# A change to a kernel

A Trainium2 kernel in raw Bass. Each change is traced through the code before it is run; then its result is given, and at the end why.

## The inputs

The reference program's inputs, by name, type and shape:

~~~text
x: float32 [16, 512, 512]
ctx_768: float32 [16, 512, 384]
L0_xattn_W_text: float32 [512, 512]
L0_xattn_b_text: float32 [512]
L0_xattn_W_audio: float32 [384, 512]
L0_xattn_b_audio: float32 [512]
L0_xattn_W_out: float32 [512, 512]
L0_xattn_b_out: float32 [512]
L0_xattn_g1: float32 [512]
L0_xattn_beta1: float32 [512]
L0_xattn_g2: float32 [512]
L0_xattn_beta2: float32 [512]
L0_xattn_g_out: float32 [512]
L0_xattn_beta_out: float32 [512]
~~~

## The kernel

This version passes the check below. Parts that the changes do not touch are left out, as marked.

~~~python
import concourse.bass as bass
from concourse import mybir
from contextlib import ExitStack
def cross_attention(nc, x_rows, x_cols, ctx_rows, ctx_cols, w_text, b_text, b_text_col, w_audio, w_audio_t, b_audio, b_audio_col,
                    w_out, b_out, g1, beta1, g2, beta2, g_out, beta_out, out):
    f32 = mybir.dt.float32
    f32r = mybir.dt.float32r
    ALU = mybir.AluOpType
    ACT = mybir.ActivationFunctionType
    AX = mybir.AxisListType
    P = 128
    BATCHES, _, ROWS_H = x_rows.shape
    H = w_out.shape[1]
    D = w_audio.shape[0]
    T = ROWS_H // H
    L = T * P
    KH = H // P
    KD = D // P
    assert T == 4 and KH == 4 and L == 512
    SCALE = float(H) ** -0.5
    EPS = 1e-5
    DMA = 16
    def done(b, per_batch, i):
        return b * per_batch + (i + 1)
    ctx = ExitStack()
    with ctx:
        def sb(name, shape, dt=f32):
            return ctx.enter_context(nc.sbuf_tensor(name, shape, dt))
        def sem(name):
            return ctx.enter_context(nc.semaphore(name))
        wt_hi, wt_lo = sb("wt_hi", [P, KH, H], f32r), sb("wt_lo", [P, KH, H], f32r)
        wa_hi, wa_lo = sb("wa_hi", [P, KD, H], f32r), sb("wa_lo", [P, KD, H], f32r)
# ... lines 33 to 36 left out
        G1, BETA1, G2, BETA2, BA, BT = range(6)
        bias_cols = sb("bias_cols", [P, 2, KH])
        ident = sb("ident", [P, P])
        ones = sb("ones", [P, P], f32r)
        consts = sb("consts", [P, 4, T])
        MINUS_HALF, EPSILON, ZERO, ONE = range(4)
        w_mean = sb("w_mean", [P, KD + KH + 2])
        xT_in, cT_in = sb("xT_in", [P, KH, L]), sb("cT_in", [P, KD, L])
        c_in = sb("c_in", [P, T, D])
        y = sb("y", [P, T, H])
        xT_hi, xT_lo = sb("xT_hi", [P, KH, L], f32r), sb("xT_lo", [P, KH, L], f32r)
        cT_hi, cT_lo = sb("cT_hi", [P, KD, L], f32r), sb("cT_lo", [P, KD, L], f32r)
        c_hi, c_lo = sb("c_hi", [P, T, D], f32r), sb("c_lo", [P, T, D], f32r)
        q_raw, k_raw = sb("q_raw", [P, KH, L]), sb("k_raw", [P, KH, L])
        work = sb("work", [P, T, L])
        squares = sb("squares", [P, KH, L])
        total_hi, total_lo = sb("total_hi", [P, L], f32r), sb("total_lo", [P, L], f32r)
        q_rstd, k_rstd = sb("q_rstd", [P, L]), sb("k_rstd", [P, L])
        qT_hi, qT_lo = sb("qT_hi", [P, KH, L], f32r), sb("qT_lo", [P, KH, L], f32r)
        kT_hi, kT_lo = sb("kT_hi", [P, KH, L], f32r), sb("kT_lo", [P, KH, L], f32r)
        pT_hi, pT_lo = sb("pT_hi", [P, T, L], f32r), sb("pT_lo", [P, T, L], f32r)
# ... lines 58 to 63 left out
        bank = [ctx.enter_context(nc.psum_tensor(f"bank{i}", [P, 512], f32)) for i in range(8)]
        A, B = bank[0:4], bank[4:8]
# ... lines 66 to 77 left out
        s_const = sem("constants_made")
# ... lines 79 to 89 left out
        s_chi, s_clo = sem("c_hi_made"), sem("c_lo_made")
        s_xres = sem("x_plus_res")
        class Side:
            def __init__(self, name, inT, in_hi, in_lo, w_hi, w_lo, chunks, raw, rstd, hi, lo, bias, g, beta):
                self.inT, self.in_hi, self.in_lo, self.w_hi, self.w_lo = inT, in_hi, in_lo, w_hi, w_lo
                self.chunks, self.raw, self.rstd, self.hi, self.lo = chunks, raw, rstd, hi, lo
                self.bias, self.g, self.beta = bias, g, beta
                self.product_made = sem(name + "_product")
                self.biased = sem(name + "_biased")
                self.squared = sem(name + "_squared")
                self.added = sem(name + "_squares_added")
                self.total_hi, self.total_lo = sem(name + "_total_hi"), sem(name + "_total_lo")
                self.summed = sem(name + "_summed")
                self.var_made = sem(name + "_var")
                self.rstd_made = sem(name + "_rstd")
                self.normed = sem(name + "_normed")
                self.affine = sem(name + "_affine")
                self.hi_made, self.lo_made = sem(name + "_hi"), sem(name + "_lo")
        audio = Side("audio", cT_in, cT_hi, cT_lo, wa_hi, wa_lo, KD, k_raw, k_rstd, kT_hi, kT_lo, 0, G2, BETA2)
        text = Side("text", xT_in, xT_hi, xT_lo, wt_hi, wt_lo, KH, q_raw, q_rstd, qT_hi, qT_lo, 1, G1, BETA1)
        s_smm, s_smax, s_sbias, s_exp = (
            sem("scores_product"), sem("scores_max"), sem("scores_bias"), sem("exp_made"))
        s_pinv = sem("p_inv_made")
        s_ptr, s_phi, s_plo = sem("pT_in_psum"), sem("pT_hi_made"), sem("pT_lo_made")
        s_pcmm, s_pchi, s_pclo = sem("p_ctx_product"), sem("pcT_hi_made"), sem("pcT_lo_made")
# ... lines 115 to 121 left out
        def _(sp):
            def load_xT(b):
                sp.dma_start(xT_in[:, :, :], x_cols[b, :, :]
                             .rearrange("p (c l) -> p c l", c=KH)).then_inc(s_xTin, DMA)
            def load_cT(b):
                sp.dma_start(cT_in[:, :, :], ctx_cols[b, :, :]
                             .rearrange("p (c l) -> p c l", c=KD)).then_inc(s_cTin, DMA)
            def load_c(b):
                sp.dma_start(c_in[:, :, :], ctx_rows[b, :, :]
                             .rearrange("p (t d) -> p t d", t=T)).then_inc(s_cin, DMA)
            def load_x(b):
                sp.dma_start(y[:, :, :], x_rows[b, :, :]
                             .rearrange("p (t h) -> p t h", t=T)).then_inc(s_xin, DMA)
            for inp, src, w, w_src, landed, w_landed, chunks in (
                    (cT_in, ctx_cols, wa_in, w_audio, s_cT0, s_wa, KD),
                    (xT_in, x_cols, wt_in, w_text, s_xT0, s_wt, KH)):
                for c in range(chunks):
                    sp.dma_start(w[:, c, :], w_src[c * P:(c + 1) * P, :]).then_inc(w_landed[c], DMA)
                    sp.dma_start(inp[:, c, :], src[0, :, c * L:(c + 1) * L]).then_inc(landed[c], DMA)
            sp.wait_ge(s_cTlo, KD)
            load_cT(1)
            sp.wait_ge(s_xTlo, KH)
            load_xT(1)
            sp.wait_ge(s_wvmm, KD)
            load_c(0)
            sp.wait_ge(s_resmm, 1)
            load_x(0)
            def step(b, next1=True, next2=True):
                if next2:
                    sp.wait_ge(s_xTlo, done(b + 1, KH, KH - 1))
                    load_xT(b + 2)
                    sp.wait_ge(s_cTlo, done(b + 1, KD, KD - 1))
                    load_cT(b + 2)
                if next1:
                    sp.wait_ge(s_clo, done(b, 1, 0))
                    load_c(b + 1)
                if not next1:
                    for t in range(T):
                        sp.wait_ge(s_yout, done(b, T, t))
                        sp.dma_start(out[b, :, t * H:(t + 1) * H], y[:, t, :]).then_inc(s_stored, DMA)
                    return
                sp.wait_ge(s_yout, done(b, T, T - 1))
                sp.dma_start(out[b, :, :].rearrange("p (t h) -> p t h", t=T), y[:, :, :]).then_inc(s_stored, DMA)
                sp.wait_ge(s_stored, DMA * (b + 1))
                load_x(b + 1)
            step(0)
            with sp.Fori(1, BATCHES - 2) as b:
                step(b)
            step(BATCHES - 2, next2=False)
            step(BATCHES - 1, next1=False, next2=False)
            sp.wait_ge(s_stored, DMA * (BATCHES - 1 + T))
        @block.tensor
        def _(pe):
            def product(psum, pairs, chunks, before_chunk=lambda k: None):
                for k in range(chunks):
                    before_chunk(k)
                    for n, (l, r) in enumerate(pairs):
                        last = nc.tensor.matmul(psum, l(k), r(k), start=(k == 0 and n == 0),
                                                stop=(k == chunks - 1 and n == len(pairs) - 1))
                return last
            def halves(t, left_hi, left_lo, right_hi, right_lo):
                rows = slice(t * P, (t + 1) * P)
                lh, ll = (lambda k: left_hi[:, k, rows]), (lambda k: left_lo[:, k, rows])
                rh, rl = (lambda k: right_hi[:, k, :]), (lambda k: right_lo[:, k, :])
                return [(lh, rh), (lh, rl), (ll, rh)]
            def tile_product(t, left_hi, left_lo, right_hi, right_lo, chunks, psum, before_chunk=lambda k: None):
                return product(psum, halves(t, left_hi, left_lo, right_hi, right_lo), chunks, before_chunk)
            def project_as_cut(side, banks, in_hi_made, in_lo_made, w_hi_made, w_lo_made):
                for k in range(side.chunks):
                    for n in range(3):
# ... lines 192 to 197 left out
                        for c in range(KH):
                            l, r = halves(c, side.w_hi, side.w_lo, side.in_hi, side.in_lo)[n]
                            last = nc.tensor.matmul(banks[c][:, :], l(k), r(k), start=(k == 0 and n == 0),
                                                    stop=(k == side.chunks - 1 and n == 2))
                            if k == side.chunks - 1 and n == 2:
                                last.then_inc(side.product_made, 1)
            def project(side, c):
                tile_product(c, side.w_hi, side.w_lo, side.in_hi, side.in_lo, side.chunks,
                             B[c][:, :]).then_inc(side.product_made, 1)
            def project_audio(b, reused=True):
                pe.wait_ge(s_cTlo, done(b, KD, KD - 1))
                for c in range(KH):
                    if reused:
                        pe.wait_ge(s_y, done(b - 2, T, c))
                    elif c == 0:
                        pe.wait_ge(s_wvlo, KD)
                    elif c == 3:
                        pe.wait_ge(s_res, 1)
                    project(audio, c)
            def project_text(b, chunks):
                pe.wait_ge(s_xTlo, done(b, KH, KH - 1))
                for c in chunks:
                    pe.wait_ge(audio.biased, done(b, KH, c))
                    project(text, c)
            def sum_partitions(side, b, psum):
                pe.wait_ge(side.total_lo, done(b, 1, 0))
                nc.tensor.matmul(psum, ones[:, :], total_hi[:, :], start=True, stop=False)
                nc.tensor.matmul(psum, ones[:, :], total_lo[:, :], start=False, stop=True).then_inc(side.summed, 1)
            def scores(b):
                pe.wait_ge(text.lo_made, done(b, KH, 0))
                def chunk(k):
                    pe.wait_ge(audio.lo_made, done(b, KH, k))
                    if k:
                        pe.wait_ge(text.lo_made, done(b, KH, k))
                for t in range(T):
                    tile_product(t, qT_hi, qT_lo, kT_hi, kT_lo, KH, A[t][:, :],
                                 chunk if t == 0 else lambda k: None).then_inc(s_smm, 1)
            def probs_t(b):
                pe.wait_ge(s_exp, done(b, T, T - 1))
                for j in range(T):
                    for t in range(T):
                        last = nc.tensor.transpose(A[j][:, t * P:(t + 1) * P], work[:, t, j * P:(j + 1) * P],
                                                   ident[:, :])
                    last.then_inc(s_ptr, 1)
            def probs_ctx(b, chunks):
                pe.wait_ge(s_clo, done(b, 1, 0))
                pe.wait_ge(s_plo, done(b, T, T - 1))
                for i in chunks:
                    d = slice(i * P, (i + 1) * P)
                    ch, cl = (lambda j: c_hi[:, j, d]), (lambda j: c_lo[:, j, d])
                    ph, pl = (lambda j: pT_hi[:, j, :]), (lambda j: pT_lo[:, j, :])
                    product(A[i][:, :], [(ch, ph), (cl, ph), (ch, pl)], T).then_inc(s_pcmm, 1)
            def output(b, next1):
                def chunk(k):
                    pe.wait_ge(s_pclo, done(b, KD, k))
                for t in range(T):
                    if next1:
                        pe.wait_ge(text.biased, done(b + 1, KH, t))
                    else:
                        pe.wait_ge(s_y, done(b - 1, T, t))
                    tile_product(t, pcT_hi, pcT_lo, wv_hi, wv_lo, KD, B[t][:, :],
                                 chunk if t == 0 else lambda k: None).then_inc(s_omm, 1)
            project_as_cut(audio, B, s_cThi, s_cTlo, s_wahi, s_walo)
            project_as_cut(text, A, s_xThi, s_xTlo, s_wthi, s_wtlo)
            pe.wait_ge(s_waT, DMA)
            pe.wait_ge(s_wo, DMA)
            for i in range(KD):
                pe.wait_ge(audio.biased, i + 1)
                for k in range(KH):
                    last = nc.tensor.matmul(B[i][:, :], waT_in[:, k, i * P:(i + 1) * P], wo_in[:, k, :],
                                            start=(k == 0), stop=(k == KH - 1))
                last.then_inc(s_wvmm, 1)
                if i == 1:
                    pe.wait_ge(s_ones, 1)
                    sum_partitions(audio, 0, B[3][:, :])
            sum_partitions(text, 0, A[3][:, :])
            pe.wait_ge(audio.var_made, 1)
            pe.wait_ge(s_bacols, 1)
            for k in range(KH):
                last = nc.tensor.matmul(B[3][:, :], ba_cols[:, k, 0:P], wo_in[:, k, :],
                                        start=(k == 0), stop=(k == KH - 1))
            last.then_inc(s_resmm, 1)
            pe.wait_ge(s_const, 5)
            def step(b, first=False, next1=True):
                scores(b)
                if next1:
                    project_audio(b + 1, reused=not first)
                probs_t(b)
                if next1:
                    project_text(b + 1, (0, 1))
                    pe.wait_ge(s_plo, done(b, T, T - 1))
                    sum_partitions(audio, b + 1, A[3][:, :])
                    project_text(b + 1, (2, 3))
                probs_ctx(b, (0, 1))
                if next1:
                    pe.wait_ge(audio.var_made, done(b + 1, 1, 0))
                    sum_partitions(text, b + 1, A[3][:, :])
                probs_ctx(b, (2,))
                output(b, next1)
            step(0, first=True)
            with pe.Fori(1, BATCHES - 1) as b:
                step(b)
            step(BATCHES - 1, next1=False)
        @block.scalar
        def _(act):
            def cut_xT(b, chunks):
                if 0 in chunks:
                    act.wait_ge(s_xTin, DMA * b)
                for c in chunks:
                    nc.scalar.activation(xT_hi[:, c, :], xT_in[:, c, :], ACT.Copy).then_inc(s_xThi, 1)
            def cut_cT(b):
                act.wait_ge(s_cTin, DMA * b)
                for c in range(KD):
                    nc.scalar.activation(cT_hi[:, c, :], cT_in[:, c, :], ACT.Copy).then_inc(s_cThi, 1)
            def first_hi(side, w, w_hi, w_col, landed, hi_made, w_hi_made):
                for c in range(side.chunks):
                    act.wait_ge(landed[c], DMA)
                    nc.scalar.activation(side.in_hi[:, c, :], side.inT[:, c, :], ACT.Copy).then_inc(hi_made, 1)
                    act.wait_ge(s_wmean, 2 * (w_col + c) + 2)
                    nc.scalar.activation(w_hi[:, c, :], w[:, c, :], ACT.Identity,
                                         bias=w_mean[:, w_col + c:w_col + c + 1]).then_inc(w_hi_made, 1)
            def cut_c(b):
                act.wait_ge(s_cin, DMA * (b + 1))
                nc.scalar.activation(c_hi[:, :, :], c_in[:, :, :], ACT.Copy).then_inc(s_chi, 1)
            def square(side, b, chunks):
                if side is text and 0 in chunks:
                    act.wait_ge(audio.total_lo, done(b, 1, 0))
                for c in chunks:
                    act.wait_ge(side.biased, done(b, KH, c))
                    nc.scalar.activation(squares[:, c, :], side.raw[:, c, :], ACT.Square).then_inc(side.squared, 1)
            def cut_total(side, b):
                act.wait_ge(side.added, done(b, 3, 2))
                nc.scalar.activation(total_hi[:, :], squares[:, 0, :], ACT.Copy).then_inc(side.total_hi, 1)
            def variance(side, b, psum):
                act.wait_ge(side.summed, done(b, 1, 0))
                nc.scalar.activation(side.rstd[:, :], psum[:, :], ACT.Identity, scale=1.0 / H,
                                     bias=consts[:, EPSILON, 0:1]).then_inc(side.var_made, 1)
            def affine(side, b, chunks=range(KH + 1)):
                for c in chunks:
                    if c < KH:
                        act.wait_ge(side.normed, done(b, KH, c))
                        nc.scalar.activation(side.raw[:, c, :], side.raw[:, c, :], ACT.Identity,
                                             scale=cols[:, side.g, c:c + 1],
                                             bias=cols[:, side.beta, c:c + 1]).then_inc(side.affine, 1)
                    if c:
                        act.wait_ge(side.affine, done(b, KH, c - 1))
                        nc.scalar.activation(side.hi[:, c - 1, :], side.raw[:, c - 1, :],
                                             ACT.Copy).then_inc(side.hi_made, 1)
            def exps(b, tiles):
                for t in tiles:
                    act.wait_ge(s_sbias, done(b, T, t))
                    nc.scalar.activation(work[:, t, :], A[t][:, :], ACT.Exp, scale=SCALE,
                                         bias=s_bias[:, t:t + 1],
                                         accum_out=p_sum[:, t:t + 1]).then_inc(s_exp, 1)
            def probs_hi(b):
                for j in range(T):
                    act.wait_ge(s_ptr, done(b, T, j))
                    nc.scalar.activation(pT_hi[:, j, :], A[j][:, :], ACT.Copy).then_inc(s_phi, 1)
            def probs_ctx_hi(b, i):
                act.wait_ge(s_pcmm, done(b, KD, i))
                nc.scalar.activation(pcT_hi[:, i, :], A[i][:, :], ACT.Copy).then_inc(s_pchi, 1)
            def norm_y(b, by_tile=False):
                for t in range(T):
                    if by_tile or t == 0:
                        act.wait_ge(s_ybias, done(b, 1, t))
                    nc.scalar.activation(y[:, t, :], y[:, t, :], ACT.Identity, scale=y_rstd[:, t:t + 1],
                                         bias=y_bias[:, t:t + 1]).then_inc(s_yn, 1)
            first_hi(audio, wa_in, wa_hi, 0, s_cT0, s_cThi, s_wahi)
            first_hi(text, wt_in, wt_hi, KD, s_xT0, s_xThi, s_wthi)
            square(audio, 0, range(KH))
            cut_total(audio, 0)
            square(text, 0, range(KH))
            act.wait_ge(s_const, 4)
            variance(audio, 0, B[3])
            cut_total(text, 0)
            affine(audio, 0)
            variance(text, 0, A[3])
            for i in range(KD):
                act.wait_ge(s_wvmm, i + 1)
                nc.scalar.activation(wv_hi[:, i, :], B[i][:, :], ACT.Copy).then_inc(s_wvhi, 1)
            affine(text, 0)
            cut_xT(1, range(KH))
            def step(b, first=False, next1=True, next2=True):
                if next1:
                    if not first:
                        act.wait_ge(s_omm, done(b - 1, T, T - 1))
                    cut_cT(b + 1)
                exps(b, (0,))
                if not first:
                    norm_y(b - 1)
                exps(b, (1,))
                cut_c(b)
                exps(b, (2, 3))
                if next1:
                    square(audio, b + 1, range(KH))
                probs_hi(b)
                if next1:
                    cut_total(audio, b + 1)
                    square(text, b + 1, (0, 1))
                    variance(audio, b + 1, A[3])
                    square(text, b + 1, (2,))
                    affine(audio, b + 1, (0, 1, 2))
                    square(text, b + 1, (3,))
                    affine(audio, b + 1, (3, 4))
                probs_ctx_hi(b, 0)
                if next2:
                    cut_xT(b + 2, (0, 1))
                if next1:
                    cut_total(text, b + 1)
                probs_ctx_hi(b, 1)
                if next2:
                    cut_xT(b + 2, (2, 3))
                if next1:
                    variance(text, b + 1, A[3])
                probs_ctx_hi(b, 2)
                if next1:
                    affine(text, b + 1)
            step(0, first=True)
            with act.Fori(1, BATCHES - 2) as b:
                step(b)
# ... lines 418 to 421 left out
        def _(dve):
            def f(ap):
                return ap.bitcast(f32)
            def row_mean(row, col, landed, landed_at):
                dve.wait_ge(landed, landed_at)
                nc.vector.reduce_sum(w_mean[:, col:col + 1], row, AX.X).then_inc(s_wmean, 1)
                dve.wait_ge(s_wmean, 2 * col + 1)
                nc.vector.tensor_scalar(w_mean[:, col:col + 1], w_mean[:, col:col + 1], -1.0 / H, None,
                                        ALU.mult).then_inc(s_wmean, 1)
# ... lines 431 to 447 left out
            def cut_xT(b, chunks):
                for c in chunks:
                    dve.wait_ge(s_xThi, done(b, KH, c))
                    nc.vector.tensor_tensor(xT_lo[:, c, :], xT_in[:, c, :], f(xT_hi[:, c, :]),
                                            ALU.subtract).then_inc(s_xTlo, 1)
            def cut_cT(b):
                for c in range(KD):
                    dve.wait_ge(s_cThi, done(b, KD, c))
                    nc.vector.tensor_tensor(cT_lo[:, c, :], cT_in[:, c, :], f(cT_hi[:, c, :]),
                                            ALU.subtract).then_inc(s_cTlo, 1)
            def cut_c(b):
                dve.wait_ge(s_chi, done(b, 1, 0))
                nc.vector.tensor_tensor(c_lo[:, :, :], c_in[:, :, :], f(c_hi[:, :, :]),
                                        ALU.subtract).then_inc(s_clo, 1)
            def add_bias(side, b, chunks, banks=B):
                for c in chunks:
                    dve.wait_ge(side.product_made, done(b, KH, c))
                    nc.vector.tensor_scalar(side.raw[:, c, :], banks[c][:, :],
                                            bias_cols[:, side.bias, c:c + 1], None,
                                            ALU.add).then_inc(side.biased, 1)
            def cut_total(side, b):
                dve.wait_ge(side.total_hi, done(b, 1, 0))
                nc.vector.tensor_tensor(total_lo[:, :], squares[:, 0, :], f(total_hi[:, :]),
                                        ALU.subtract).then_inc(side.total_lo, 1)
            def norm(side, b, c):
                if c == 0:
                    dve.wait_ge(side.rstd_made, done(b, 1, 0))
                nc.vector.tensor_tensor(side.raw[:, c, :], side.raw[:, c, :], side.rstd[:, :],
                                        ALU.mult).then_inc(side.normed, 1)
            def cut(side, b, c):
                dve.wait_ge(side.hi_made, done(b, KH, c))
                nc.vector.tensor_tensor(side.lo[:, c, :], side.raw[:, c, :], f(side.hi[:, c, :]),
                                        ALU.subtract).then_inc(side.lo_made, 1)
            def score_max(b, t):
                dve.wait_ge(s_smm, done(b, T, t))
                nc.vector.reduce_max(s_max[:, t:t + 1], A[t][:, :], AX.X).then_inc(s_smax, 1)
                dve.wait_ge(s_smax, done(b, T, t))
                nc.vector.tensor_scalar(s_bias[:, t:t + 1], s_max[:, t:t + 1], -SCALE, None,
                                        ALU.mult).then_inc(s_sbias, 1)
            def inverse_sums(b):
                dve.wait_ge(s_exp, done(b, T, T - 1))
                nc.vector.reciprocal(p_inv[:, :], p_sum[:, :]).then_inc(s_pinv, 1)
            def probs_lo(b):
                for j in range(T):
                    dve.wait_ge(s_phi, done(b, T, j))
                    nc.vector.tensor_tensor(pT_lo[:, j, :], A[j][:, :], f(pT_hi[:, j, :]),
                                            ALU.subtract).then_inc(s_plo, 1)
            def probs_ctx_lo(b, i):
                dve.wait_ge(s_pchi, done(b, KD, i))
                nc.vector.tensor_tensor(pcT_lo[:, i, :], A[i][:, :], f(pcT_hi[:, i, :]),
                                        ALU.subtract).then_inc(s_pclo, 1)
# ... lines 499 to 503 left out
            def output_rows(b, t):
                if t == 0:
                    dve.wait_ge(s_pinv, done(b, 1, 0))
                dve.wait_ge(s_xres, done(b, T, t))
                dve.wait_ge(s_omm, done(b, T, t))
                nc.vector.scalar_tensor_tensor(out=y[:, t, :], in0=B[t][:, :], scalar=p_inv[:, t:t + 1],
                                               in1=y[:, t, :], op0=ALU.mult, op1=ALU.add).then_inc(s_y, 1)
                dve.wait_ge(s_y, done(b, T, t))
                nc.vector.bn_stats(y_bn[:, t, :], y[:, t, :]).then_inc(s_ybn, 1)
                dve.wait_ge(s_walo, 1)
                dve.wait_ge(s_ybn, done(b, T, t))
                nc.vector.bn_aggr(y_mv[:, t, :], y_bn[:, t, :]).then_inc(s_ymv, 1)
            first_lo(audio, wa_in, 0, s_wa, s_cThi, s_cTlo, s_wahi, s_walo)
            first_lo(text, wt_in, KD, s_wt, s_xThi, s_xTlo, s_wthi, s_wtlo)
# ... lines 518 to 524 left out
            add_bias(text, 0, range(KH), A)
            dve.wait_ge(s_const, 4)
            nc.vector.tensor_copy(ones[:, :], consts[:, ONE, 0:1].broadcast_to([P, P])).then_inc(s_ones, 1)
            cut_total(audio, 0)
            nc.vector.tensor_copy(ba_cols, cols[:, BA, :].rearrange("p (c o) -> p c o", o=1)
                                  .broadcast_to([P, KH, P])).then_inc(s_bacols, 1)
            for c in range(KH):
                norm(audio, 0, c)
            cut_total(text, 0)
            for c in range(KH):
                cut(audio, 0, c)
            for c in range(KH):
# ... lines 537 to 539 left out
            for i in range(KD):
                dve.wait_ge(s_wvhi, i + 1)
                nc.vector.tensor_tensor(wv_lo[:, i, :], B[i][:, :], f(wv_hi[:, i, :]),
                                        ALU.subtract).then_inc(s_wvlo, 1)
            dve.wait_ge(s_rows, 3 * DMA)
            dve.wait_ge(s_resmm, 1)
            nc.vector.tensor_tensor(res_row[:, :], B[3][:, :], res_row[:, :], ALU.add).then_inc(s_res, 1)
            cut_xT(1, range(KH))
            def step(b, next1=True, next2=True):
                score_max(b, 0)
                if next1:
                    cut_cT(b + 1)
                score_max(b, 1)
                cut_c(b)
                score_max(b, 2)
                score_max(b, 3)
                inverse_sums(b)
                if next1:
                    add_bias(audio, b + 1, range(KH))
                probs_lo(b)
                if next1:
                    cut_total(audio, b + 1)
                    add_bias(text, b + 1, (0, 1, 2))
                    norm(audio, b + 1, 0)
                    norm(audio, b + 1, 1)
                    norm(audio, b + 1, 2)
                    add_bias(text, b + 1, (3,))
                    norm(audio, b + 1, 3)
                    for c in range(KH):
                        cut(audio, b + 1, c)
                probs_ctx_lo(b, 0)
                if next2:
                    cut_xT(b + 2, (0, 1))
                if next1:
                    cut_total(text, b + 1)
                probs_ctx_lo(b, 1)
                if next2:
                    cut_xT(b + 2, (2, 3))
                probs_ctx_lo(b, 2)
                if next1:
                    norm(text, b + 1, 0)
                    norm(text, b + 1, 1)
                    output_rows(b, 0)
                    norm(text, b + 1, 2)
                    cut(text, b + 1, 0)
                    norm(text, b + 1, 3)
                    output_rows(b, 1)
                    cut(text, b + 1, 1)
                    output_rows(b, 2)
                    cut(text, b + 1, 2)
                    cut(text, b + 1, 3)
                    output_rows(b, 3)
                else:
                    output_rows(b, 0)
                    for t in range(1, T):
                        output_rows(b, t)
                        scale_and_shift(b, t - 1)
                    scale_and_shift(b, T - 1)
# ... lines 598 to 603 left out
        def _(pool):
# ... lines 605 to 616 left out
            nc.gpsimd.affine_select(out=ident[:, :], in_=ident[:, :], compare_op=ALU.not_equal, fill=1.0,
                                    base=0, pattern=[[-1, P]], channel_multiplier=1).then_inc(s_const, 1)
            def add_squares(side, b, steps=(0, 1, 2)):
                for n in steps:
                    to, other = ((0, 1), (2, 3), (0, 2))[n]
                    if n < 2:
                        pool.wait_ge(side.squared, done(b, KH, other))
                    else:
                        pool.wait_ge(side.added, done(b, 3, 1))
                    nc.gpsimd.tensor_tensor(squares[:, to, :], squares[:, to, :], squares[:, other, :],
                                            ALU.add).then_inc(side.added, 1)
            def inverse_deviation(side, b):
                pool.wait_ge(side.var_made, done(b, 1, 0))
                nc.gpsimd.tensor_tensor(side.rstd[:, :], side.rstd[:, :],
                                        consts[:, MINUS_HALF, 0:1].broadcast_to([P, L]),
                                        ALU.pow).then_inc(side.rstd_made, 1)
            def add_residual(b, tiles):
                pool.wait_ge(s_xin, DMA * (b + 1))
                for t in tiles:
                    nc.gpsimd.tensor_tensor(y[:, t, :], y[:, t, :], res_row[:, :], ALU.add).then_inc(s_xres, 1)
            def norms(b, n, t):
                nc.gpsimd.tensor_tensor(y_var[:, t], y_mv[:, t, 1], consts[:, EPSILON, t], ALU.add).then_inc(s_yvar, 1)
                pool.wait_ge(s_yvar, done(b, 1, n))
                nc.gpsimd.tensor_tensor(y_rstd[:, t], y_var[:, t], consts[:, MINUS_HALF, t],
                                        ALU.pow).then_inc(s_yrs, 1)
                pool.wait_ge(s_yrs, done(b, 1, n))
                nc.gpsimd.tensor_tensor(y_mr[:, t], y_mv[:, t, 0], y_rstd[:, t], ALU.mult).then_inc(s_ymr, 1)
                pool.wait_ge(s_ymr, done(b, 1, n))
                nc.gpsimd.tensor_tensor(y_bias[:, t], consts[:, ZERO, t], y_mr[:, t],
                                        ALU.subtract).then_inc(s_ybias, 1)
            def finish(b):
                pool.wait_ge(s_ymv, done(b, T, T - 1))
                norms(b, 0, slice(0, T))
                for t in range(T):
                    pool.wait_ge(s_yn, done(b, T, t))
                    nc.gpsimd.tensor_tensor(y[:, t, :], y[:, t, :], go_row[:, :], ALU.mult).then_inc(s_yg, 1)
                    pool.wait_ge(s_yg, done(b, T, t))
                    nc.gpsimd.tensor_tensor(y[:, t, :], y[:, t, :], be_row[:, :], ALU.add).then_inc(s_yout, 1)
            def finish_last(b):
                for t in range(T):
                    pool.wait_ge(s_ymv, done(b, T, t))
                    norms(b, t, slice(t, t + 1))
            pool.wait_ge(s_const, 5)
            add_squares(audio, 0)
            add_squares(text, 0)
            inverse_deviation(audio, 0)
            inverse_deviation(text, 0)
            pool.wait_ge(s_res, 1)
            def step(b, first=False, next1=True):
                if not first:
                    finish(b - 1)
                if next1:
                    add_squares(audio, b + 1)
                add_residual(b, (0, 1))
                if next1:
                    inverse_deviation(audio, b + 1)
                    add_squares(text, b + 1, (0,))
                add_residual(b, (2, 3))
                if next1:
                    add_squares(text, b + 1, (1, 2))
                    inverse_deviation(text, b + 1)
# ... lines 678 to 682 left out
def kernel(**inputs):
# ... lines 684 to 687 left out
    P = 128
    x = _np.asarray(inputs["x"])
    c = _np.asarray(inputs["ctx_768"])
    def rows(a):
        n, r, d = a.shape
        return a.reshape(n, P, (r // P) * d)
    def columns(a):
        n, r, d = a.shape
        return a.reshape(n, P, r // P, d // P, P).transpose(0, 4, 3, 2, 1).reshape(n, P, (d // P) * r)
    def column(v):
        return v.reshape(-1, P).T
# ... lines 699 to 709 left out
    for name, a in given.items():
        a = _np.ascontiguousarray(a)
        arrays[f"in_{name}"] = a
        aps[name] = nc.dram_tensor(f"in_{name}", a.shape, _mybir.dt.from_np(a.dtype), kind="ExternalInput").ap()
    n, r, d = x.shape
    aps["out"] = nc.dram_tensor("out_rows", (n, P, (r // P) * d), _mybir.dt.float32, kind="ExternalOutput").ap()
# ... lines 716 to 719 left out
~~~

## The check

Each version is built for the chip and then run in the instruction-level simulator with its race detector on. The run must end, and the outputs must be finite and agree with the reference within bounds. A version can fail by a data race, a semaphore race, a deadlock, NaN or inf, wrong values, a read of memory that it has not written, or a refusal by the build. The simulator fills memory that was never written with NaN and refuses most reads of bytes that still belong to an earlier tile.

## Change 1, to the kernel above

~~~diff
--- before.py
+++ after.py
@@ -50,8 +50,7 @@
         q_raw, k_raw = sb("q_raw", [P, KH, L]), sb("k_raw", [P, KH, L])
         work = sb("work", [P, T, L])
         squares = sb("squares", [P, KH, L])
-        total_hi, total_lo = sb("total_hi", [P, L], f32r), sb("total_lo", [P, L], f32r)
-        q_rstd, k_rstd = sb("q_rstd", [P, L]), sb("k_rstd", [P, L])
+        diag_hi, diag_lo = sb("diag_hi", [P, T, P], f32r), sb("diag_lo", [P, T, P], f32r)
         qT_hi, qT_lo = sb("qT_hi", [P, KH, L], f32r), sb("qT_lo", [P, KH, L], f32r)
         kT_hi, kT_lo = sb("kT_hi", [P, KH, L], f32r), sb("kT_lo", [P, KH, L], f32r)
         pT_hi, pT_lo = sb("pT_hi", [P, T, L], f32r), sb("pT_lo", [P, T, L], f32r)
@@ -90,23 +89,27 @@
         s_chi, s_clo = sem("c_hi_made"), sem("c_lo_made")
         s_xres = sem("x_plus_res")
         class Side:
-            def __init__(self, name, inT, in_hi, in_lo, w_hi, w_lo, chunks, raw, rstd, hi, lo, bias, g, beta):
+            def __init__(self, name, inT, in_hi, in_lo, w_hi, w_lo, chunks, raw, hi, lo, bias, g, beta):
                 self.inT, self.in_hi, self.in_lo, self.w_hi, self.w_lo = inT, in_hi, in_lo, w_hi, w_lo
-                self.chunks, self.raw, self.rstd, self.hi, self.lo = chunks, raw, rstd, hi, lo
+                self.chunks, self.raw, self.hi, self.lo = chunks, raw, hi, lo
+                self.var, self.rstd = sb(name + "_var_eps", [P, T]), sb(name + "_rstd", [P, T])
+                self.rstd_hi, self.rstd_lo = sb(name + "_rstd_hi", [P, T], f32r), sb(name + "_rstd_lo", [P, T])
                 self.bias, self.g, self.beta = bias, g, beta
                 self.product_made = sem(name + "_product")
                 self.biased = sem(name + "_biased")
                 self.squared = sem(name + "_squared")
                 self.added = sem(name + "_squares_added")
-                self.total_hi, self.total_lo = sem(name + "_total_hi"), sem(name + "_total_lo")
                 self.summed = sem(name + "_summed")
-                self.var_made = sem(name + "_var")
-                self.rstd_made = sem(name + "_rstd")
+                self.var_made = sem(name + "_var_made")
+                self.rstd_made = sem(name + "_rstd_made")
+                self.rstd_hi_made, self.rstd_lo_made = sem(name + "_rstd_hi_made"), sem(name + "_rstd_lo_made")
+                self.diag_made = sem(name + "_diag_made")
+                self.spread = sem(name + "_rstd_spread")
                 self.normed = sem(name + "_normed")
                 self.affine = sem(name + "_affine")
                 self.hi_made, self.lo_made = sem(name + "_hi"), sem(name + "_lo")
-        audio = Side("audio", cT_in, cT_hi, cT_lo, wa_hi, wa_lo, KD, k_raw, k_rstd, kT_hi, kT_lo, 0, G2, BETA2)
-        text = Side("text", xT_in, xT_hi, xT_lo, wt_hi, wt_lo, KH, q_raw, q_rstd, qT_hi, qT_lo, 1, G1, BETA1)
+        audio = Side("audio", cT_in, cT_hi, cT_lo, wa_hi, wa_lo, KD, k_raw, kT_hi, kT_lo, 0, G2, BETA2)
+        text = Side("text", xT_in, xT_hi, xT_lo, wt_hi, wt_lo, KH, q_raw, qT_hi, qT_lo, 1, G1, BETA1)
         s_smm, s_smax, s_sbias, s_exp = (
             sem("scores_product"), sem("scores_max"), sem("scores_bias"), sem("exp_made"))
         s_pinv = sem("p_inv_made")
@@ -172,12 +175,14 @@
             sp.wait_ge(s_stored, DMA * (BATCHES - 1 + T))
         @block.tensor
         def _(pe):
-            def product(psum, pairs, chunks, before_chunk=lambda k: None):
+            def product(psum, pairs, chunks, before_chunk=lambda k: None, after_chunk=lambda k: None):
                 for k in range(chunks):
                     before_chunk(k)
                     for n, (l, r) in enumerate(pairs):
                         last = nc.tensor.matmul(psum, l(k), r(k), start=(k == 0 and n == 0),
                                                 stop=(k == chunks - 1 and n == len(pairs) - 1))
+                    if k < chunks - 1:
+                        after_chunk(k)
                 return last
             def halves(t, left_hi, left_lo, right_hi, right_lo):
                 rows = slice(t * P, (t + 1) * P)
@@ -201,9 +206,9 @@
                                                     stop=(k == side.chunks - 1 and n == 2))
                             if k == side.chunks - 1 and n == 2:
                                 last.then_inc(side.product_made, 1)
-            def project(side, c):
-                tile_product(c, side.w_hi, side.w_lo, side.in_hi, side.in_lo, side.chunks,
-                             B[c][:, :]).then_inc(side.product_made, 1)
+            def project(side, c, after_chunk=lambda k: None):
+                product(B[c][:, :], halves(c, side.w_hi, side.w_lo, side.in_hi, side.in_lo), side.chunks,
+                        after_chunk=after_chunk).then_inc(side.product_made, 1)
             def project_audio(b, reused=True):
                 pe.wait_ge(s_cTlo, done(b, KD, KD - 1))
                 for c in range(KH):
@@ -214,15 +219,23 @@
                     elif c == 3:
                         pe.wait_ge(s_res, 1)
                     project(audio, c)
-            def project_text(b, chunks):
+            def project_text(b, c, after_chunk=lambda k: None):
                 pe.wait_ge(s_xTlo, done(b, KH, KH - 1))
-                for c in chunks:
-                    pe.wait_ge(audio.biased, done(b, KH, c))
-                    project(text, c)
-            def sum_partitions(side, b, psum):
-                pe.wait_ge(side.total_lo, done(b, 1, 0))
-                nc.tensor.matmul(psum, ones[:, :], total_hi[:, :], start=True, stop=False)
-                nc.tensor.matmul(psum, ones[:, :], total_lo[:, :], start=False, stop=True).then_inc(side.summed, 1)
+                pe.wait_ge(audio.biased, done(b, KH, c))
+                project(text, c, after_chunk)
+            def sum_partitions(side, b, bank, t):
+                if t == 0:
+                    pe.wait_ge(side.added, done(b, 3, 2))
+                last = nc.tensor.matmul(bank[:, t:t + 1], squares[:, 0, t * P:(t + 1) * P], consts[:, ONE, 0:1],
+                                        start=True, stop=True)
+                if t == T - 1:
+                    last.then_inc(side.summed, 1)
+            def spread(side, b, bank):
+                pe.wait_ge(side.diag_made, done(b, 2, 1))
+                for diag in (diag_hi, diag_lo):
+                    last = nc.tensor.matmul(bank[:, :], ones[:, :], diag[:, :, :].rearrange("p t i -> p (t i)"),
+                                            start=(diag is diag_hi), stop=(diag is diag_lo))
+                last.then_inc(side.spread, 1)
             def scores(b):
                 pe.wait_ge(text.lo_made, done(b, KH, 0))
                 def chunk(k):
@@ -239,18 +252,17 @@
                         last = nc.tensor.transpose(A[j][:, t * P:(t + 1) * P], work[:, t, j * P:(j + 1) * P],
                                                    ident[:, :])
                     last.then_inc(s_ptr, 1)
-            def probs_ctx(b, chunks):
+            def probs_ctx(b, i, after_chunk=lambda k: None):
                 pe.wait_ge(s_clo, done(b, 1, 0))
                 pe.wait_ge(s_plo, done(b, T, T - 1))
-                for i in chunks:
-                    d = slice(i * P, (i + 1) * P)
-                    ch, cl = (lambda j: c_hi[:, j, d]), (lambda j: c_lo[:, j, d])
-                    ph, pl = (lambda j: pT_hi[:, j, :]), (lambda j: pT_lo[:, j, :])
-                    product(A[i][:, :], [(ch, ph), (cl, ph), (ch, pl)], T).then_inc(s_pcmm, 1)
-            def output(b, next1):
+                d = slice(i * P, (i + 1) * P)
+                ch, cl = (lambda j: c_hi[:, j, d]), (lambda j: c_lo[:, j, d])
+                ph, pl = (lambda j: pT_hi[:, j, :]), (lambda j: pT_lo[:, j, :])
+                product(A[i][:, :], [(ch, ph), (cl, ph), (ch, pl)], T, after_chunk=after_chunk).then_inc(s_pcmm, 1)
+            def output(b, tiles, next1=True):
                 def chunk(k):
                     pe.wait_ge(s_pclo, done(b, KD, k))
-                for t in range(T):
+                for t in tiles:
                     if next1:
                         pe.wait_ge(text.biased, done(b + 1, KH, t))
                     else:
@@ -267,11 +279,19 @@
                     last = nc.tensor.matmul(B[i][:, :], waT_in[:, k, i * P:(i + 1) * P], wo_in[:, k, :],
                                             start=(k == 0), stop=(k == KH - 1))
                 last.then_inc(s_wvmm, 1)
-                if i == 1:
+                if i == 0:
+                    pe.wait_ge(audio.biased, KH)
+                    pe.wait_ge(s_const, 4)
+                    for t in range(T):
+                        sum_partitions(audio, 0, B[3], t)
+                elif i == 1:
                     pe.wait_ge(s_ones, 1)
-                    sum_partitions(audio, 0, B[3][:, :])
-            sum_partitions(text, 0, A[3][:, :])
-            pe.wait_ge(audio.var_made, 1)
+                    pe.wait_ge(text.biased, KH)
+                    for t in range(T):
+                        sum_partitions(text, 0, A[3], t)
+                    spread(audio, 0, B[3])
+            spread(text, 0, A[3])
+            pe.wait_ge(audio.normed, KH)
             pe.wait_ge(s_bacols, 1)
             for k in range(KH):
                 last = nc.tensor.matmul(B[3][:, :], ba_cols[:, k, 0:P], wo_in[:, k, :],
@@ -283,17 +303,26 @@
                 if next1:
                     project_audio(b + 1, reused=not first)
                 probs_t(b)
-                if next1:
-                    project_text(b + 1, (0, 1))
-                    pe.wait_ge(s_plo, done(b, T, T - 1))
-                    sum_partitions(audio, b + 1, A[3][:, :])
-                    project_text(b + 1, (2, 3))
-                probs_ctx(b, (0, 1))
-                if next1:
-                    pe.wait_ge(audio.var_made, done(b + 1, 1, 0))
-                    sum_partitions(text, b + 1, A[3][:, :])
-                probs_ctx(b, (2,))
-                output(b, next1)
+                if not next1:
+                    for i in range(KD):
+                        probs_ctx(b, i)
+                    output(b, range(T), next1=False)
+                    return
+                project_text(b + 1, 0)
+                pe.wait_ge(s_plo, done(b, T, T - 1))
+                sum_partitions(audio, b + 1, A[3], 0)
+                project_text(b + 1, 1, lambda k: sum_partitions(audio, b + 1, A[3], k + 1))
+                project_text(b + 1, 2)
+                spread(audio, b + 1, A[3])
+                project_text(b + 1, 3)
+                probs_ctx(b, 0)
+                probs_ctx(b, 1)
+                pe.wait_ge(audio.normed, done(b + 1, KH, KH - 1))
+                sum_partitions(text, b + 1, A[3], 0)
+                probs_ctx(b, 2, lambda k: sum_partitions(text, b + 1, A[3], k + 1))
+                output(b, (0,))
+                spread(text, b + 1, A[3])
+                output(b, (1, 2, 3))
             step(0, first=True)
             with pe.Fori(1, BATCHES - 1) as b:
                 step(b)
@@ -321,17 +350,17 @@
                 nc.scalar.activation(c_hi[:, :, :], c_in[:, :, :], ACT.Copy).then_inc(s_chi, 1)
             def square(side, b, chunks):
                 if side is text and 0 in chunks:
-                    act.wait_ge(audio.total_lo, done(b, 1, 0))
+                    act.wait_ge(audio.summed, done(b, 1, 0))
                 for c in chunks:
                     act.wait_ge(side.biased, done(b, KH, c))
                     nc.scalar.activation(squares[:, c, :], side.raw[:, c, :], ACT.Square).then_inc(side.squared, 1)
-            def cut_total(side, b):
-                act.wait_ge(side.added, done(b, 3, 2))
-                nc.scalar.activation(total_hi[:, :], squares[:, 0, :], ACT.Copy).then_inc(side.total_hi, 1)
-            def variance(side, b, psum):
+            def variance(side, b, bank):
                 act.wait_ge(side.summed, done(b, 1, 0))
-                nc.scalar.activation(side.rstd[:, :], psum[:, :], ACT.Identity, scale=1.0 / H,
+                nc.scalar.activation(side.var[:, :], bank[:, 0:T], ACT.Identity, scale=1.0 / H,
                                      bias=consts[:, EPSILON, 0:1]).then_inc(side.var_made, 1)
+            def cut_rstd(side, b):
+                act.wait_ge(side.rstd_made, done(b, 1, 0))
+                nc.scalar.activation(side.rstd_hi[:, :], side.rstd[:, :], ACT.Copy).then_inc(side.rstd_hi_made, 1)
             def affine(side, b, chunks=range(KH + 1)):
                 for c in chunks:
                     if c < KH:
@@ -365,13 +394,13 @@
             first_hi(audio, wa_in, wa_hi, 0, s_cT0, s_cThi, s_wahi)
             first_hi(text, wt_in, wt_hi, KD, s_xT0, s_xThi, s_wthi)
             square(audio, 0, range(KH))
-            cut_total(audio, 0)
-            square(text, 0, range(KH))
             act.wait_ge(s_const, 4)
             variance(audio, 0, B[3])
-            cut_total(text, 0)
+            square(text, 0, range(KH))
+            cut_rstd(audio, 0)
+            variance(text, 0, A[3])
+            cut_rstd(text, 0)
             affine(audio, 0)
-            variance(text, 0, A[3])
             for i in range(KD):
                 act.wait_ge(s_wvmm, i + 1)
                 nc.scalar.activation(wv_hi[:, i, :], B[i][:, :], ACT.Copy).then_inc(s_wvhi, 1)
@@ -392,9 +421,9 @@
                     square(audio, b + 1, range(KH))
                 probs_hi(b)
                 if next1:
-                    cut_total(audio, b + 1)
+                    variance(audio, b + 1, A[3])
                     square(text, b + 1, (0, 1))
-                    variance(audio, b + 1, A[3])
+                    cut_rstd(audio, b + 1)
                     square(text, b + 1, (2,))
                     affine(audio, b + 1, (0, 1, 2))
                     square(text, b + 1, (3,))
@@ -402,8 +431,6 @@
                 probs_ctx_hi(b, 0)
                 if next2:
                     cut_xT(b + 2, (0, 1))
-                if next1:
-                    cut_total(text, b + 1)
                 probs_ctx_hi(b, 1)
                 if next2:
                     cut_xT(b + 2, (2, 3))
@@ -411,6 +438,7 @@
                     variance(text, b + 1, A[3])
                 probs_ctx_hi(b, 2)
                 if next1:
+                    cut_rstd(text, b + 1)
                     affine(text, b + 1)
             step(0, first=True)
             with act.Fori(1, BATCHES - 2) as b:
@@ -465,14 +493,17 @@
                     nc.vector.tensor_scalar(side.raw[:, c, :], banks[c][:, :],
                                             bias_cols[:, side.bias, c:c + 1], None,
                                             ALU.add).then_inc(side.biased, 1)
-            def cut_total(side, b):
-                dve.wait_ge(side.total_hi, done(b, 1, 0))
-                nc.vector.tensor_tensor(total_lo[:, :], squares[:, 0, :], f(total_hi[:, :]),
-                                        ALU.subtract).then_inc(side.total_lo, 1)
-            def norm(side, b, c):
+            def diagonals(side, b):
+                for diag, column, made in ((diag_hi, side.rstd, side.rstd_made), (diag_lo, side.rstd_lo, side.rstd_lo_made)):
+                    dve.wait_ge(made, done(b, 1, 0))
+                    nc.vector.tensor_tensor(diag[:, :, :],
+                                            ident[:, :].rearrange("p (o i) -> p o i", o=1).broadcast_to([P, T, P]),
+                                            column[:, :].rearrange("p (t o) -> p t o", o=1).broadcast_to([P, T, P]),
+                                            ALU.mult).then_inc(side.diag_made, 1)
+            def norm(side, b, c, bank=A[3]):
                 if c == 0:
-                    dve.wait_ge(side.rstd_made, done(b, 1, 0))
-                nc.vector.tensor_tensor(side.raw[:, c, :], side.raw[:, c, :], side.rstd[:, :],
+                    dve.wait_ge(side.spread, done(b, 1, 0))
+                nc.vector.tensor_tensor(side.raw[:, c, :], side.raw[:, c, :], bank[:, :],
                                         ALU.mult).then_inc(side.normed, 1)
             def cut(side, b, c):
                 dve.wait_ge(side.hi_made, done(b, KH, c))
@@ -525,12 +556,13 @@
             add_bias(text, 0, range(KH), A)
             dve.wait_ge(s_const, 4)
             nc.vector.tensor_copy(ones[:, :], consts[:, ONE, 0:1].broadcast_to([P, P])).then_inc(s_ones, 1)
-            cut_total(audio, 0)
             nc.vector.tensor_copy(ba_cols, cols[:, BA, :].rearrange("p (c o) -> p c o", o=1)
                                   .broadcast_to([P, KH, P])).then_inc(s_bacols, 1)
+            dve.wait_ge(s_const, 5)
+            diagonals(audio, 0)
             for c in range(KH):
-                norm(audio, 0, c)
-            cut_total(text, 0)
+                norm(audio, 0, c, B[3])
+            diagonals(text, 0)
             for c in range(KH):
                 cut(audio, 0, c)
             for c in range(KH):
@@ -558,8 +590,9 @@
                     add_bias(audio, b + 1, range(KH))
                 probs_lo(b)
                 if next1:
-                    cut_total(audio, b + 1)
-                    add_bias(text, b + 1, (0, 1, 2))
+                    add_bias(text, b + 1, (0,))
+                    diagonals(audio, b + 1)
+                    add_bias(text, b + 1, (1, 2))
                     norm(audio, b + 1, 0)
                     norm(audio, b + 1, 1)
                     norm(audio, b + 1, 2)
@@ -570,13 +603,12 @@
                 probs_ctx_lo(b, 0)
                 if next2:
                     cut_xT(b + 2, (0, 1))
-                if next1:
-                    cut_total(text, b + 1)
                 probs_ctx_lo(b, 1)
                 if next2:
                     cut_xT(b + 2, (2, 3))
                 probs_ctx_lo(b, 2)
                 if next1:
+                    diagonals(text, b + 1)
                     norm(text, b + 1, 0)
                     norm(text, b + 1, 1)
                     output_rows(b, 0)
@@ -627,9 +659,11 @@
                                             ALU.add).then_inc(side.added, 1)
             def inverse_deviation(side, b):
                 pool.wait_ge(side.var_made, done(b, 1, 0))
-                nc.gpsimd.tensor_tensor(side.rstd[:, :], side.rstd[:, :],
-                                        consts[:, MINUS_HALF, 0:1].broadcast_to([P, L]),
+                nc.gpsimd.tensor_tensor(side.rstd[:, :], side.var[:, :], consts[:, MINUS_HALF, :],
                                         ALU.pow).then_inc(side.rstd_made, 1)
+                pool.wait_ge(side.rstd_hi_made, done(b, 1, 0))
+                nc.gpsimd.tensor_tensor(side.rstd_lo[:, :], side.rstd[:, :], side.rstd_hi[:, :].bitcast(f32),
+                                        ALU.subtract).then_inc(side.rstd_lo_made, 1)
             def add_residual(b, tiles):
                 pool.wait_ge(s_xin, DMA * (b + 1))
                 for t in tiles:
@@ -658,8 +692,8 @@
                     norms(b, t, slice(t, t + 1))
             pool.wait_ge(s_const, 5)
             add_squares(audio, 0)
+            inverse_deviation(audio, 0)
             add_squares(text, 0)
-            inverse_deviation(audio, 0)
             inverse_deviation(text, 0)
             pool.wait_ge(s_res, 1)
             def step(b, first=False, next1=True):
@@ -667,9 +701,9 @@
                     finish(b - 1)
                 if next1:
                     add_squares(audio, b + 1)
+                    inverse_deviation(audio, b + 1)
                 add_residual(b, (0, 1))
                 if next1:
-                    inverse_deviation(audio, b + 1)
                     add_squares(text, b + 1, (0,))
                 add_residual(b, (2, 3))
                 if next1:
~~~

### Trace

1. The hunks in order.
- Buffers: `total_hi/lo` and `q_rstd/k_rstd` (four [P, 512]) go; `diag_hi/lo` ([P, 4, 128], f32r) come.
- `Side`: per-side `var`, `rstd`, `rstd_hi`, `rstd_lo` ([P, 4]); semaphores `rstd_hi_made`, `rstd_lo_made`, `diag_made`, `spread` replace `total_hi/lo`.
- PE helpers: `product` gains `after_chunk`; `project`, `project_text`, `probs_ctx`, `output` take single indices or tiles; `sum_partitions` writes one column of a bank per call; `spread` is new.
- PE prologue: sums move to i == 0 (B[3]) and i == 1 (A[3]), then spreads.
- PE step: sums interleave with projections; spreads on A[3].
- ACT: `square` waits `audio.summed`; `variance` reads 4 columns; `cut_rstd` is new; prologue and step are reordered.
- DVE: `diagonals` is new; `norm` reads a PSUM bank; prologue and step are reordered.
- Pool: `inverse_deviation` works on [P, 4] and makes `rstd_lo`; it moves earlier.

2. Space and operands. Removed: 4 x 2048 = 8192 bytes per partition. Added: 2 x 2048, plus 2 sides x 4 x 16 = 128, so 4224. SBUF shrinks. Semaphores per side: two removed, four added. Pool operands (`var`, `rstd`, `consts`, `rstd_hi`) are all SBUF, which GpSimd needs. DVE `norm` takes one PSUM input and one SBUF input; the Trainium skill allows at most one tensor input from PSUM. PE outputs are PSUM columns or a 512-column fp32 bank. These close.

3. Does `after_chunk` cover all columns? With `chunks` = 4 (KH in `project_text`, T in `probs_ctx`), the test `if k < chunks - 1` runs k = 0, 1, 2 and so t = 1, 2, 3; t = 0 is called just before. Column t = 3 carries `summed`. Each column is a complete start-and-stop product, so clearing the bank's written-bits loses no partial sum, and the interleaved accumulation is in B[1] or A[2], another bank. Closed.

4. Prologue bank use. Is B[3] free at i == 0? `pe.wait_ge(audio.biased, KH)` says DVE has read all four B banks. A[3] at i == 1 has `text.biased, KH`. `spread(audio, 0, B[3])` waits `diag_made` 2, which follows `rstd_made`, which follows `var_made`, so ACT's read of B[3] is over. `pe.wait_ge(audio.normed, KH)` precedes the residual product into B[3]. Closed.

5. Does the prologue proceed? ACT: `square(audio, 0, ...)`, `variance`, `square(text, 0, range(KH))`, `cut_rstd(audio, 0)`. The text squares need `text.biased` 1 to 4; DVE runs `add_bias(text, 0, range(KH), A)` in full before `diagonals(audio, 0)`. Pool makes `rstd` and, after `rstd_hi_made` 1, `rstd_lo`; it then adds the text squares. PE sums text into A[3], waits audio `diag_made` 2, spreads, and later waits text `diag_made` 2. DVE reaches `diagonals(text, 0)` after four audio norms, which need `audio.spread` 1, already ahead on PE. ACT makes text variance and `rstd_hi` before `affine(audio, 0)`. The printed chain advances; lines 537 to 539 and 518 to 524 are left out.

6. Reuse of `squares` and `diag`. Text squares overwrite after `audio.summed`; the next audio squares follow ACT's own earlier wait on `text.summed`. `diagonals(text, ...)` follows `norm(audio, ., 0)`, which waits `audio.spread`, so PE has finished reading `diag`. The next audio diagonals follow `norm(text, ., 0)` likewise. `rstd` and `rstd_lo` are rewritten only after a sum that PE issues behind its `diag_made` wait. Closed.

7. Step 0, b + 1 = 1, on each queue around the audio statistics. PE: `project_text(1, 0)`, wait `s_plo` 4, the four audio sums inside `project_text(1, 1, ...)`, then `project_text(1, 2)`, then `spread(audio, 1, A[3])`. The sums need `audio.added` 6, which Pool gives once ACT's four audio squares are done. `text.product_made` reaches 6 and `audio.summed` reaches 2 without obstacle.

8. DVE after `probs_lo(0)`: `add_bias(text, b + 1, (0,))` takes `text.biased` from 4 to 5. Then `diagonals(audio, b + 1)`, whose first pass waits `audio.rstd_made` >= 2 and whose second waits `audio.rstd_lo_made` >= 2. Only after it comes `add_bias(text, b + 1, (1, 2))`, taking `text.biased` to 6 and 7.

9. Who gives `rstd_lo_made` 2? Pool's `inverse_deviation(audio, 1)`: it waits `var_made` 2, issues the power (`rstd_made` 2), then `pool.wait_ge(side.rstd_hi_made, done(b, 1, 0))`, value 2. Only `cut_rstd(audio, 1)` on ACT increments `rstd_hi_made`.

10. When does ACT reach that? After `probs_hi(0)`: `variance(audio, 1, A[3])` gives `var_made` 2, then `square(text, b + 1, (0, 1))`, then `cut_rstd(audio, b + 1)`. In `square`, chunk 0 waits `text.biased` >= 5 and passes. Chunk 1 waits `done(1, 4, 1)` = 1 x 4 + 2 = 6.

11. Can `text.biased` reach 6? `add_bias` on DVE is the only line incrementing `side.biased`, and its next text chunk stands behind `diagonals(audio, 1)`. Thus ACT waits for DVE (`text.biased` 6), DVE for Pool (`rstd_lo_made` 2), Pool for ACT (`rstd_hi_made` 2). Each queue is in order and each wait precedes the instruction the next one needs; the Trainium skill describes these engine queues as strict FIFO. The prologue escapes because there all four text biases precede the diagonals. The cycle does not depend on timing.

12. Remaining places. PE would stall at `spread(audio, 1, A[3])` on `diag_made` 4, with `diag_made` at 3. The text half of the step is sound in order: `diagonals(text, ...)` follows `probs_ctx_lo(b, 2)`, and ACT's `cut_rstd(text, ...)` waits only for Pool's power after `variance(text, ...)`. PE runs `output(b, (0,))` before `spread(text, ...)`, and needs no later DVE output rows for it. The next `scores` write A[3] after `text.lo_made` of chunk 3, later than the last norm. No second fault is seen.

13. Weighing: the three-engine cycle in step 0 is certain on every schedule, before any output of the first batch is stored, and no earlier race or refusal was found. The forecast is that the run stops with ACT, DVE and Pool waiting on each other.

Verdict before the run: it deadlocks (chance of passing: 2 in 100).

### Result

The version deadlocked.

~~~text
DeadlockException: Deadlock detected!
simulate(): machine quiescent with 43 timeline(s) still parked — deadlock:
  core 0 I-1206: parked on SemWait { wait: SyncWait { sync_type: semaphore, id: 161, ant_name: Some("text_biased"), wait_mode: sem_ge_imm, wait_value: Some(6), wait_reg: None }, receive_overhead_ns: 8 }
  core 0 I-1725: parked on SemWait { wait: SyncWait { sync_type: semaphore, id: 153, ant_name: Some("audio_rstd_lo_made"), wait_mode: sem_ge_imm, wait_value: Some(2), wait_reg: None }, receive_overhead_ns: 7 }
[cut]
~~~

## Trying a fix

Steps 8 to 11 found this fault: ACT is parked on `text_biased` 6, DVE on `audio_rstd_lo_made` 2. A repair must supply the second text bias before DVE blocks; moving chunk 1 ahead of `diagonals` does so and leaves ACT's order alone.

~~~diff
--- before.py
+++ after.py
@@ -591,7 +591,7 @@
                 probs_lo(b)
                 if next1:
-                    add_bias(text, b + 1, (0,))
+                    add_bias(text, b + 1, (0, 1))
                     diagonals(audio, b + 1)
-                    add_bias(text, b + 1, (1, 2))
+                    add_bias(text, b + 1, (2,))
                     norm(audio, b + 1, 0)
                     norm(audio, b + 1, 1)
~~~

PE projects text chunk 1 and finishes the audio sums before `spread`, so neither needs the diagonals. DVE then brings `text.biased` to 6, ACT reaches `cut_rstd`, Pool makes `rstd_lo`, and DVE proceeds. Counts and space are unchanged. The remaining risk is a fault the deadlock hid: the interleaved sums in `A[3]`, or the reuse of `diag_hi` and `squares` in later batches. The printed waits appear to order these, so a pass is likely. Chance of passing: 86 in 100.

The patched version passed the check.

The run confirms that the patch removes the deadlock and that the check shows no fault behind it; the patched version was not run on a chip. It cures the fault. DVE now starts `diagonals(audio, b + 1)` only after PE's text product for chunk 1. By the code, squaring only chunk 0 on ACT before `cut_rstd` would also break the cycle (not run), so the sentence above that a repair must supply the second text bias before DVE blocks is too strict.

## Why change 1 failed

The deciding rule is program order in the code together with the Trainium skill's strict FIFO for these three engines: a wait at the head of a queue holds back everything behind it, including an increment that another engine needs.

The kernel before the change ran `add_bias(text, b + 1, (0, 1, 2))` before DVE waited for `rstd_made`, so the two text biases that ACT's squares before `variance(audio, b + 1, A[3])` needed stood ahead of that wait. A chip would hang too (not run).

The trace in hindsight. Steps 8 to 11 decided it and hold; Pool's wait in step 9 rests on the code. Step 7 is loose in one point: the first of the four audio sums stands just before `project_text(1, 1, ...)`, as step 3 says, and only three run inside it, which changes nothing here. Step 12's view that the text half holds no second fault fits the pass of the patched version, which left that half's diagonals, norms and `cut_rstd` unchanged. Step 5 set aside lines left out; since the run parked at wait values belonging to b + 1 = 1, the prologue did get past its own diagonals.

To carry over. When a value is handed on in a relay across engines that each run in order, list for each engine the instructions placed before its link of the relay, and check with semaphore counts that none of them waits for work another engine has queued behind a later link.
